# Router logits computed transposed, four tiles to a PSUM bank, with the context work rescheduled across the tile loop

A Trainium2 kernel in raw Bass, reviewed for correctness before it was run.

## The reference

~~~python
import numpy as np
import jax
import jax.numpy as jnp
def _softmax(x, axis=-1):
    return jax.nn.softmax(x, axis=axis)
def _gelu(x):
    return jax.nn.gelu(x, approximate=True)
def _silu(x):
    return jax.nn.silu(x)
def _sigmoid(x):
    return jax.nn.sigmoid(x)
def _layernorm(x, axis=-1, eps=1e-05):
    m = jnp.mean(x, axis=axis, keepdims=True)
    v = jnp.var(x, axis=axis, keepdims=True)
    return (x - m) / jnp.sqrt(v + eps)
def _scatter_add(tgt, idx, src, axis=0):
    return tgt.at[idx].add(src)
def _segment_sum(src, seg, n):
    return jax.ops.segment_sum(src, seg, n)
kernel_name = 'mk_flamingo_gated_d1_seqx_r2_9d30e7'
def setup_inputs(seed: int=0):
    np.random.seed(seed)
    _w = jnp.asarray
    def _rec_inputs():
        import jax
        import jax.numpy as jnp
        _rk = jax.random.key(seed)
        x = 0.5 + 0.2887 * jax.random.normal(jax.random.fold_in(_rk, 1), (4, 1024, 1024), jnp.float32)
        _lenS = 1024 - jax.random.randint(jax.random.fold_in(_rk, 7), (4,), 0, max(1, 1024 // 4) + 1, jnp.int32)
        _lenS2 = 1024 - jax.random.randint(jax.random.fold_in(_rk, 8), (4,), 0, max(1, 1024 // 4) + 1, jnp.int32)
        _ctx_512P = jax.random.normal(jax.random.fold_in(_rk, 11), (4, 16, 256), jnp.float32)
        _ctx_512c = jax.random.dirichlet(jax.random.fold_in(_rk, 511), 0.3 * jnp.ones((16,), jnp.float32), (4, 1024))
        _ctx_512t = jnp.einsum('bsk,bkd->bsd', _ctx_512c, _ctx_512P)
        _ctx_512t = _ctx_512t * jax.lax.rsqrt(jnp.mean(jnp.square(_ctx_512t)) + 1e-12) * 0.953939
        ctx_512 = 7.22013e-05 + 1.00017 * (_ctx_512t + 0.3 * jax.random.normal(jax.random.fold_in(_rk, 611), (4, 1024, 256), jnp.float32))
        _g = jax.random.normal(jax.random.fold_in(_rk, 9001), (2, 1), jnp.float32)
        _g = jnp.sign(_g) * jnp.maximum(jnp.abs(_g), 1.0) + (_g == 0) * 1.0
        g_xattn = _g[0]
        g_ffn = _g[1]
        return (x, ctx_512, g_xattn, g_ffn)
    x, ctx_512, g_xattn, g_ffn = _rec_inputs()
    def _L0_xattn_setup():
        import jax, jax.numpy as jnp
        import numpy as np
        P_ASEM = 0.6
        key = jax.random.key(seed)
        k1, k2, k3 = jax.random.split(key, 3)
        B, N, D = (8, 1024, 256)
        x = jax.random.normal(k1, (B, N, D), dtype=jnp.float32)
        adj = jax.random.uniform(k2, (B, N, N), dtype=jnp.float32)
        bound = 1.0 / np.sqrt(2 * D)
        W = jax.random.uniform(k3, (1, 2 * D), dtype=jnp.float32, minval=-bound, maxval=bound)
        b = jnp.zeros((1,), dtype=jnp.float32)
        return {'x': x, 'adj': adj, 'W': W, 'b': b}
    _L0_xattn_all = _L0_xattn_setup()
    _L0_xattn_in = {k: v for k, v in _L0_xattn_all.items() if k in ('W', 'b')}
    del _L0_xattn_all
    def _L0_ffn_setup():
        import jax, jax.numpy as jnp
        import numpy as np
        B, S, H, E = (4, 1024, 1024, 8)
        key = jax.random.key(seed)
        k_x, k_wg, k_w, k_b = jax.random.split(key, 4)
        x = jax.random.normal(k_x, (B, S, H), dtype=jnp.float32)
        wg = jax.random.normal(k_wg, (H, E), dtype=jnp.float32) * (1.0 / np.sqrt(H))
        W = jax.random.normal(k_w, (E, H, H), dtype=jnp.float32) * (1.0 / np.sqrt(H))
        b = jax.random.normal(k_b, (E, H), dtype=jnp.float32) * 0.01
        return {'x': x, 'wg': wg, 'W': W, 'b': b}
    _L0_ffn_all = _L0_ffn_setup()
    _L0_ffn_in = {k: v for k, v in _L0_ffn_all.items() if k in ('wg', 'W', 'b')}
    del _L0_ffn_all
    return {'x': x, 'ctx_512': ctx_512, 'g_xattn': g_xattn, 'g_ffn': g_ffn, 'L0_xattn_W': _L0_xattn_in['W'], 'L0_xattn_b': _L0_xattn_in['b'], 'L0_ffn_wg': _L0_ffn_in['wg'], 'L0_ffn_W': _L0_ffn_in['W'], 'L0_ffn_b': _L0_ffn_in['b']}
def reference(x, ctx_512, g_xattn, g_ffn, L0_xattn_W, L0_xattn_b, L0_ffn_wg, L0_ffn_W, L0_ffn_b):
    import jax
    import jax.numpy as jnp
    def _L0_xattn_ref(x, adj, W, b):
        import jax, jax.numpy as jnp
        import numpy as np
        P_ASEM = 0.6
        D = x.shape[-1]
        Wi = W[:, :D]
        Wj = W[:, D:]
        si = jnp.einsum('bnd,d->bn', x, Wi[0])
        sj = jnp.einsum('bnd,d->bn', x, Wj[0])
        xij = jax.nn.sigmoid(si[:, :, None] + sj[:, None, :] + b[0])
        return P_ASEM * xij + (1.0 - P_ASEM) * adj
    def _L0_ffn_ref(x, wg, W, b):
        import jax, jax.numpy as jnp
        import numpy as np
        B, S, H, E = (4, 1024, 1024, 8)
        Bv, Sv, Hv = x.shape
        Ev = W.shape[0]
        xt = x.reshape(-1, Hv)
        logits = xt @ wg
        probs = jax.nn.softmax(logits, axis=-1)
        idx = jnp.argmax(probs, axis=-1)
        gate = jnp.take_along_axis(probs, idx[:, None], axis=1)
        onehot = jax.nn.one_hot(idx, Ev, dtype=x.dtype)
        expert_out = jnp.einsum('nh,eoh->neo', xt, W) + b[None, :, :]
        combine = onehot * gate
        out = jnp.einsum('ne,neo->no', combine, expert_out)
        return out.reshape(Bv, Sv, Hv)
    x = x + jnp.tanh(g_xattn[0]) * _L0_xattn_ref(ctx_512, _layernorm(x, axis=-1), L0_xattn_W, L0_xattn_b)
    x = x + jnp.tanh(g_ffn[0]) * _L0_ffn_ref(_layernorm(x, axis=-1), L0_ffn_wg, L0_ffn_W, L0_ffn_b)
    return x
_drawn_inputs = setup_inputs
def setup_inputs(seed=0):
    import zlib
    import numpy as np
    out = dict(_drawn_inputs(seed))
    spreads = {}
    factors = {'L0_ffn_b': 8.0}
    for name, (base, spread) in spreads.items():
        noise = np.random.default_rng([zlib.crc32(name.encode()), seed]).standard_normal(out[name].shape)
        drawn = base * np.exp(spread * noise) if base else spread * noise
        out[name] = jnp.asarray(drawn.astype(out[name].dtype))
    for name, factor in factors.items():
        out[name] = (out[name] * factor).astype(out[name].dtype)
    return out
~~~

## The kernel before

This version passed the check below.

Parts that the change does not touch are left out, as marked.

~~~python
from contextlib import ExitStack
import numpy as np
import concourse.bass as bass
from concourse import mybir
P = 128
F32 = mybir.dt.float32
F32R = mybir.dt.float32r
BF16 = mybir.dt.bfloat16
U32 = mybir.dt.uint32
I32 = mybir.dt.int32
ALU = mybir.AluOpType
ACT = mybir.ActivationFunctionType
AX = mybir.AxisListType
MIX = 0.6
EPS = 1e-5
def build(nc, x, ctx, g_xattn, g_ffn, mix_w, mix_b, wg, W, bias, out):
    B, S, H = x.shape
    D = ctx.shape[2]
    E = W.shape[0]
    N = B * S
    T = N // P
    K = H // P
    DC = D // P
    TB = S // P
    RING = 4
    assert (K, TB, DC) == (8, 8, 2) and T % RING == 0
    SLOTS = (N + E * (P - 1)) // P + 1
    assert SLOTS % RING == 0
    TAB = SLOTS + RING
    HALF = 512
    KH = K // 2
    G = 2 * K
    WP = 4
    NOBODY = 2 * N
    META = 4
    CG = 4
    NCG = T // CG
# ... lines 38 to 40 left out
    x1_rows = nc.dram_tensor("x1_rows", [N, H], F32, kind="Internal").ap()
    x1_t = x1_rows.rearrange("(b p c) h -> b c p h", b=B, c=TB)
    tok_rows = nc.dram_tensor("tok_rows", [N, META], F32, kind="Internal").ap()
    def tile_of(rows, t):
        return rows[bass.ds(t // TB, 1), bass.ds(t % TB, 1)].rearrange("b c p h -> (b c p) h")
    def group_of(rows, g):
        return rows[bass.ds(g // 2, 1), bass.ds(g % 2, 1)].rearrange("b a p h -> (b a p) h")
    w_blocks = W.rearrange("e (j p) h -> e j p h", p=P)
    st = ExitStack()
    with st:
        def sb(name, shape, dt=F32, where=st):
            return where.enter_context(nc.sbuf_tensor(name, shape, dt))
        def sem(name):
            return st.enter_context(nc.semaphore(name))
        ident = sb("ident", [P, P])
        w_raw = sb("w_raw", [P, K, H])
        bias_bc = sb("bias_bc", [P, 2, H])
        meta_gat = sb("meta_gat", [P, RING, META])
        slot_row = sb("slot_row", [P, TAB], U32)
        gather_row = sb("gather_row", [P, RING], U32)
        scatter_row = sb("scatter_row", [P, RING], U32)
        n_filled = sb("n_filled", [1, 1], I32)
        slot_tab = sb("slot_tab", [1, 2, TAB], I32)
        zone1 = ExitStack()
        with zone1:
            x_in = sb("x_in", [P, RING, H], F32, zone1)
            ctx_in = sb("ctx_in", [P, 2, CG * D], F32, zone1)
            ctx_tr = sb("ctx_tr", [P, CG, DC, P], F32, zone1)
            x1_tr = sb("x1_tr", [P, K, P], F32, zone1)
            zone1_end = nc.sbuf_base
        x_gat = sb("x_gat", [P, RING, H])
        xn = sb("xn", [P, H])
        xt_hi = sb("xt_hi", [P, K, P], F32R)
        xt_lo = sb("xt_lo", [P, K, P], F32R)
        res = sb("res", [P, 2, H])
        assert zone1_end <= nc.sbuf_base
        zone2 = ExitStack()
        with zone2:
            sb("even_weights", [P, 2, K, H], F32, zone2)
            tiles_zone = ExitStack()
            with tiles_zone:
                x1 = sb("x1", [P, RING, H], F32, tiles_zone)
                sig = sb("sig", [P, 2, H], F32, tiles_zone)
                sj = sb("sj", [P, 2, P, TB], F32, tiles_zone)
                tiles_end = nc.sbuf_base
            lane_hot = sb("lane_hot", [P, T, P], F32, zone2)
            slot_hot = sb("slot_hot", [P, T, TAB], F32, zone2)
            slot_val = sb("slot_val", [P, T, TAB], F32, zone2)
            sb("gap", [P, (tiles_end - nc.sbuf_base) // 4], F32, zone2)
            def sa(name, shape, dt=F32):
                return sb(name, shape, dt, zone2)
            ones = sa("ones", [P, P])
            ones_bf = sa("ones_bf", [P, P], BF16)
# ... lines 94 to 97 left out
            gates = sa("gates", [P, 3])
            th = sa("th", [P, 2])
            c_sig = sa("c_sig", [P, 1])
            c_ln = sa("c_ln", [P, 1])
            half_b = sa("half_b", [P, 1])
            minus_half = sa("minus_half", [P, T])
            wg_sb = sa("wg_sb", [P, K, E])
            wg_mean = sa("wg_mean", [P, E])
            wg_c = sa("wg_c", [P, K, E])
            ln_raw = sa("ln_raw", [P, RING, 2, 6])
            ln_mv = sa("ln_mv", [P, RING, 2])
            ln_rs = sa("ln_rs", [P, RING, 4])
            ln_b = sa("ln_b", [P, RING])
            x1_raw = sa("x1_raw", [P, RING, 2, 6])
            si = sa("si", [P, T])
            mv_ring = sa("mv_ring", [P, RING, 2])
            x1_mv = sa("x1_mv", [P, T, 2])
            iota_lane = sa("iota_lane", [P, P])
            iota_slot = sa("iota_slot", [P, TAB])
            iota_full = sa("iota_full", [P, T])
            iota_pick = sa("iota_pick", [P, E])
            pick = sa("pick", [P, E, T])
            onehot = sa("onehot", [P, E, T], BF16)
            scaled = sa("scaled", [P, E, T])
            upto = sa("upto", [P, E, T])
            place = sa("place", [P, E, T])
            seg = sa("seg", [P, E, T])
            full = sa("full", [P, E, T])
            top = sa("top", [P, T])
            top_pick = sa("top_pick", [P, T])
            esum = sa("esum", [P, T])
# ... lines 129 to 133 left out
            tok = sa("tok", [P, T, META])
            n_slots = sa("n_slots", [P, E])
            slot_end = sa("slot_end", [P, E])
            slot_start = sa("slot_start", [P, E])
            first_slot = sa("first_slot", [1, E])
            cmp_a = sa("cmp_a", [1, TAB, E])
            cmp_b = sa("cmp_b", [1, TAB, E])
            tab_f = sa("tab_f", [1, 3, TAB])
            zone2_end = nc.sbuf_base
        wt = sb("wt", [P, 2, 2, K, H], F32R)
        assert zone2_end <= nc.sbuf_base
        bank = [st.enter_context(nc.psum_tensor(f"bank{i}", [P, HALF], F32)) for i in range(8)]
        out_ps = bank[0:2]
        xt_ps = bank[2:4]
        w_ps = bank[4:8]
        ctx_ps, sj_ps, si_ps, mean_ps, lg_ps = bank[0:2], bank[4], bank[5], bank[6], bank[7]
        rank_ps, total_ps = bank[0][:, 0:E * T], bank[0][:, E * T:2 * E * T]
        row_ps = bank[1]
        x_landed = [sem(f"x_landed{r}") for r in range(RING)]
        ctx_landed = [sem(f"ctx_landed{r}") for r in range(2)]
        x1_stored = [sem(f"x1_stored{r}") for r in range(RING)]
        w_landed = [sem(f"w_landed{j}") for j in range(K)]
        row_landed = [sem(f"row_landed{r}") for r in range(RING)]
        row_stored = [sem(f"row_stored{r}") for r in range(2)]
        meta_landed = [sem(f"meta_landed{r}") for r in range(RING)]
        gates_landed = sem("gates_landed")
        wcol_landed = sem("wcol_landed")
        wg_landed = sem("wg_landed")
        bias_landed = sem("bias_landed")
        tok_stored = sem("tok_stored")
        pool_step = sem("pool_step")
# ... lines 165 to 172 left out
        wgc_ready = sem("wgc_ready")
        ctx_turned = sem("ctx_turned")
        ctx_copied = sem("ctx_copied")
        sj_summed = sem("sj_summed")
        sj_ready = sem("sj_ready")
        sig_ready = sem("sig_ready")
        raw_ready = sem("raw_ready")
        mv_ready = sem("mv_ready")
        lin_ready = sem("lin_ready")
        x1_ready = sem("x1_ready")
        raw1_ready = sem("raw1_ready")
        mv1_ready = sem("mv1_ready")
        mv_kept = sem("mv_kept")
        x1_turned = sem("x1_turned")
        x1_copied = sem("x1_copied")
        logits_ready = sem("logits_ready")
        iotas_ready = sem("iotas_ready")
        onehot_ready = sem("onehot_ready")
        less_max = sem("less_max")
        rstd_ready = sem("rstd_ready")
        scaled_ready = sem("scaled_ready")
        exp_ready = sem("exp_ready")
        gate_ready = sem("gate_ready")
        ranks_ready = sem("ranks_ready")
        slots_ready = sem("slots_ready")
        hot_ready = sem("hot_ready")
        rows_summed = sem("rows_summed")
        rows_ready = sem("rows_ready")
        slots_told = sem("slots_told")
        w_turned = sem("w_turned")
        w_hi_ready = sem("w_hi_ready")
# ... lines 204 to 213 left out
        LAST = T // RING - 1
        CTX_LOOPS = NCG - 2
        Q = T // 4
        W0_FIRST, W0_SECOND = 2, 4
        @block.sync
        def _(sp):
# ... lines 220 to 223 left out
            sp.dma_start(gates[:, 2:3], mix_b.unsqueeze(0).to_broadcast([P, 1])).then_inc(gates_landed, 16)
            with nc.allow_non_contiguous_dma(reason="512 weights, once, as columns"):
                sp.dma_start(wcol[:, :], mix_w.rearrange("a (c p) -> p (a c)", p=P)).then_inc(wcol_landed, 16)
            for r in range(RING):
# ... lines 228 to 230 left out
            sp.dma_start(ctx_in[:, 0, :], group_of(ctx_t, 2)).then_inc(ctx_landed[0], 16)
            def tiles(i, ctx_par=None, more_x=True):
                for r in range(RING):
                    t = RING * i + r
# ... lines 235 to 238 left out
                    if r == 0 and ctx_par is not None:
                        sp.wait_ge(ctx_turned, i + 2)
                        sp.dma_start(ctx_in[:, ctx_par, :], group_of(ctx_t, i + 3)).then_inc(ctx_landed[ctx_par], 16)
                    if isinstance(i, int) and i >= LAST - 1:
                        j = RING * (i - LAST + 1) + r
# ... lines 244 to 259 left out
            def load_bias(e):
                sp.wait_ge(w_lo_ready, G * e + 1)
                sp.dma_start(bias_bc[:, bass.ds(e % 2, 1), :].rearrange("p a h -> p (a h)"),
                             bias[bass.ds(e, 1), :].to_broadcast([P, H])).then_inc(bias_landed, 16)
            load_weights(1)
            with sp.Fori(1, E - 1) as e:
# ... lines 266 to 269 left out
        def _(pool):
# ... lines 271 to 282 left out
            link(nc.gpsimd.affine_select(out=rank_f[:, :], in_=ones[:, :], compare_op=ALU.is_gt, fill=0.0,
                                         base=0, pattern=[[1, P]], channel_multiplier=-1))
            nc.gpsimd.tensor_scalar(rank_w[:, :], rank_f[:, :], -1.0, None, ALU.add).then_inc(masks_ready, 1)
            pool.wait_ge(scales_ready, 1)
            def settled(done, value):
                pool.wait_ge(done, value)
                pool.sem_inc(pool_passed, 1)
            def linear(t, r):
                first = steps[0] + 5 * t
                settled(mv_ready, t + 1)
                nc.gpsimd.tensor_scalar(ln_rs[:, r, 0:1], ln_mv[:, r, 1:2], EPS, None, ALU.add).then_inc(pool_step, 1)
                settled(pool_step, first + 1)
                nc.gpsimd.tensor_tensor(ln_rs[:, r, 1:2], ln_rs[:, r, 0:1], minus_half[:, 0:1],
# ... lines 296 to 299 left out
                settled(pool_step, first + 3)
                nc.gpsimd.tensor_scalar(ln_rs[:, r, 3:4], ln_rs[:, r, 2:3], 1.0, None, ALU.add).then_inc(pool_step, 1)
                nc.gpsimd.tensor_scalar(ln_b[:, r:r + 1], ln_mv[:, r, 0:1], ln_rs[:, r, 2:3], -1.0,
                                        ALU.mult, ALU.mult).then_inc(pool_step, 1)
# ... lines 304 to 314 left out
            nc.gpsimd.iota(row[:, :].rearrange("p (b c) -> p b c", c=TB), [[S, B], [1, TB]], base=-NOBODY,
                           channel_multiplier=TB, allow_small_or_imprecise_dtypes=True).then_inc(iotas_ready, 1)
            with pool.Fori(0, T // RING) as i:
                for r in range(RING):
# ... lines 319 to 324 left out
            link(nc.gpsimd.tensor_tensor(tok[:, :, 2], x1_mv[:, :, 0], rstd[:, :], ALU.mult))
            nc.gpsimd.tensor_scalar(tok[:, :, 2], tok[:, :, 2], -1.0, None, ALU.mult).then_inc(rstd_ready, 1)
            pool.wait_ge(less_max, 1)
            nc.gpsimd.tensor_tensor(scaled[:, :, :], scaled[:, :, :], rstd[:, :].unsqueeze(1).to_broadcast([P, E, T]),
# ... lines 329 to 337 left out
            def gather(t, r, nth):
                nc.gpsimd.tensor_copy(gather_row[:, r:r + 1], slot_row[:, bass.ds(t, 1)]).then_inc(pool_step, 1)
                settled(pool_step, base + nth + 1)
                nc.gpsimd.indirect_dma_start(
                    out=x_gat[:, r, :], out_offset=None, in_=x1_rows,
                    in_offset=bass.IndirectOffsetOnAxis(ap=gather_row[:, r:r + 1], axis=0),
                    bounds_check=N - 1, oob_is_err=False).then_inc(row_landed[r], 16)
                nc.gpsimd.indirect_dma_start(
                    out=meta_gat[:, r, :], out_offset=None, in_=tok_rows,
                    in_offset=bass.IndirectOffsetOnAxis(ap=gather_row[:, r:r + 1], axis=0),
                    bounds_check=N - 1, oob_is_err=False).then_inc(meta_landed[r], 16)
            def scatter(t, r, nth):
                nc.gpsimd.tensor_copy(scatter_row[:, r:r + 1], slot_row[:, bass.ds(t, 1)]).then_inc(pool_step, 1)
                settled(pool_step, base + nth + 1)
                nc.gpsimd.indirect_dma_start(
                    out=out_rows, out_offset=bass.IndirectOffsetOnAxis(ap=scatter_row[:, r:r + 1], axis=0),
                    in_=res[:, r % 2, :], in_offset=None,
                    bounds_check=N - 1, oob_is_err=False).then_inc(row_stored[r % 2], 16)
            AHEAD = RING - 1
            for r in range(AHEAD):
                gather(r, r, r)
            pool.wait_ge(slots_told, 1)
            with pool.Fori(0, SLOTS // RING) as i:
                for r in range(RING):
                    t = RING * i + r
                    kind = pool.value_load(slot_tab[0:1, 0, bass.ds(t, 1)], min_val=0, max_val=2)
                    with pool.If(kind > 0):
                        settled(res_ready[1], t)
                        gather(t + AHEAD, (r + AHEAD) % RING, AHEAD + 2 * t)
                        pool.wait_ge(res_ready[0], t + 1)
                        settled(res_ready[1], t + 1)
                        scatter(t, r, AHEAD + 2 * t + 1)
                    with pool.Else():
                        pool.nop()
            filled = pool.value_load(n_filled[0:1, 0:1], min_val=E, max_val=SLOTS - 1)
# ... lines 373 to 375 left out
        def _(act):
            act.wait_ge(gates_landed, 48)
            nc.scalar.activation(th[:, :], gates[:, 0:2], ACT.Tanh).then_inc(tanh_ready, 1)
            def ctx_copy(g):
                act.wait_ge(ctx_turned, g + 1)
                for b in range(2):
                    last = nc.scalar.activation(
                        ctx_tr[:, 2 * b:2 * b + 2, :, :].rearrange("p c d n -> p (c d n)"), ctx_ps[b][:, :], ACT.Copy)
                last.then_inc(ctx_copied, 1)
            def sj_copy(g):
                act.wait_ge(sj_summed, g + 1)
                nc.scalar.activation(
                    sj[:, bass.ds((g // 2) % 2, 1), :, bass.ds(CG * (g % 2), CG)].rearrange("p a n c -> p c (a n)"),
                    sj_ps[:, :].rearrange("p (c n) -> p c n", c=CG), ACT.Identity, bias=half_b[:, 0:1])
                nc.scalar.activation(si[:, bass.ds(CG * g, CG)], si_ps[:, 0:CG], ACT.Identity,
                                     bias=half_b[:, 0:1]).then_inc(sj_ready, 1)
            def sigmoid(t, r):
                act.wait_ge(sj_ready, 2 * (t // TB) + 2)
                nc.scalar.activation(
                    sig[:, r % 2, :], sj[:, bass.ds((t // TB) % 2, 1), :, :].rearrange("p a n c -> p (a n c)"),
                    ACT.Sigmoid, bias=si[:, bass.ds(t, 1)]).then_inc(sig_ready, 1)
            act.wait_ge(scales_ready, 1)
            for g in range(2):
                ctx_copy(g)
                sj_copy(g)
            sigmoid(0, 0)
            def tiles(i, more_ctx, last=False):
                for r in range(RING):
                    t = RING * i + r
                    if more_ctx and r == 0:
                        ctx_copy(i + 2)
                    if not (last and r == RING - 1):
                        act.wait_ge(x1_ready, t)
                        sigmoid(t + 1, (r + 1) % RING)
                    if more_ctx and r == 1:
                        sj_copy(i + 2)
                    for g in range(2):
                        act.wait_ge(x1_turned, 2 * t + g + 1)
                        nc.scalar.activation(x1_tr[:, KH * g:KH * (g + 1), :].rearrange("p k n -> p (k n)"),
                                             xt_ps[g][:, :], ACT.Copy).then_inc(x1_copied, 1)
            with act.Fori(0, CTX_LOOPS) as i:
                tiles(i, True)
            for i in range(CTX_LOOPS, LAST):
                tiles(i, False)
            tiles(LAST, False, last=True)
            def cut_high(e, g, par):
                act.wait_ge(w_turned, G * e + g + 1)
                j, kh = g // 2, g % 2
                nc.scalar.activation(
                    wt[:, bass.ds(par, 1), 0, KH * kh:KH * (kh + 1), P * j:P * (j + 1)]
                    .rearrange("p a k o -> p (a k) o"),
                    w_ps[g % WP][:, :].rearrange("p (k o) -> p k o", k=KH), ACT.Copy).then_inc(w_hi_ready, 1)
            def normalise(t, r):
                act.wait_ge(row_landed[r], 16 * ((t - r) // RING + 1))
                act.wait_ge(meta_landed[r], 16 * ((t - r) // RING + 1))
                nc.scalar.activation(xn[:, :], x_gat[:, r, :], ACT.Identity,
                                     bias=meta_gat[:, r, 2:3], scale=meta_gat[:, r, 1:2]).then_inc(xn_ready, 1)
            def xt_high(t, g, first=False):
                act.wait_ge(xt_turned[g], t + 1)
                if not first:
                    act.wait_ge(xt_used if g == 0 else sum_ready[1], t)
                nc.scalar.activation(xt_hi[:, KH * g:KH * (g + 1), :].rearrange("p k n -> p (k n)"),
                                     xt_ps[g][:, :], ACT.Copy).then_inc(xt_hi_ready[g], 1)
            for g in range(WP):
                cut_high(0, g, 0)
            act.wait_ge(scaled_ready, 1)
            nc.scalar.activation(scaled[:, :, :], scaled[:, :, :], ACT.Exp).then_inc(exp_ready, 1)
            for g in range(WP, 12):
# ... lines 444 to 447 left out
            for g in range(2):
                xt_high(0, g, first=True)
            act.wait_ge(slots_told, 1)
            with act.Fori(0, SLOTS // RING) as i:
                for r in range(RING):
                    t = RING * i + r
                    kind = act.value_load(slot_tab[0:1, 0, bass.ds(t, 1)], min_val=0, max_val=2)
                    with act.If(kind > 1):
                        e = act.value_load(slot_tab[0:1, 1, bass.ds(t, 1)], min_val=0, max_val=E - 1)
                        par = act.snap((e + 1) % 2)
                        normalise(t + 1, (r + 1) % RING)
                        for g in range(12):
# ... lines 460 to 473 left out
        def _(dve):
# ... lines 475 to 481 left out
            nc.vector.tensor_scalar(c_ln[:, :], th[:, 0:1], 1.0 - MIX, None, ALU.mult)
            nc.vector.tensor_scalar(half_b[:, :], gates[:, 2:3], 0.5, None, ALU.mult).then_inc(scales_ready, 1)
            dve.wait_ge(wcol_landed, 16)
            for c in range(DC):
                last = nc.vector.tensor_copy(wj_bc[:, c, :], wcol[:, DC + c:DC + c + 1].to_broadcast([P, P]))
            last.then_inc(wj_ready, 1)
            dve.wait_ge(mean_ready, 1)
            link(nc.vector.tensor_reduce(wg_mean[:, :], mean_ps[:, 0:K * E].rearrange("p (k e) -> p e k", k=K),
# ... lines 490 to 501 left out
            def moments(t, r):
                settled(raw_ready, t + 1)
                nc.vector.bn_aggr(ln_mv[:, r, :], ln_raw[:, r, :, :].rearrange("p a b -> p (a b)")).then_inc(mv_ready, 1)
            def tiles(i, last=False):
                for r in range(RING):
                    t = RING * i + r
# ... lines 508 to 523 left out
                dve.wait_ge(mv1_ready, RING * i + RING)
                nc.vector.tensor_copy(x1_mv[:, bass.ds(RING * i, RING), :], mv_ring[:, :, :]).then_inc(mv_kept, 1)
            for t in range(2):
                stats(t, t)
                moments(t, t)
            with dve.Fori(0, LAST) as i:
                tiles(i)
            tiles(LAST, last=True)
            def cut_low(e, g, par):
                dve.wait_ge(w_hi_ready, G * e + g + 1)
                j, kh = g // 2, g % 2
                where = wt[:, bass.ds(par, 1), :, KH * kh:KH * (kh + 1), P * j:P * (j + 1)]
                nc.vector.tensor_tensor(where[:, :, 1].rearrange("p a k o -> p (a k) o"),
                                        w_ps[g % WP][:, :].rearrange("p (k o) -> p k o", k=KH),
                                        where[:, :, 0].rearrange("p a k o -> p (a k) o").bitcast(F32),
                                        ALU.subtract).then_inc(w_lo_ready, 1)
            def mark(ins):
                steps[0] += 1
                ins.then_inc(dve_step, 1)
                return steps[0]
            def after(step):
                dve.wait_ge(dve_step, step)
            def by_token(ap):
                return ap.rearrange("p e t -> p t e")
            def per_token(ap):
                return ap.unsqueeze(1).to_broadcast([P, E, T])
            products = lg_ps[:, 0:E * T].rearrange("p (e t) -> p e t", e=E)
            link(nc.vector.memset(seg[:, :, :], 1.0))
            link(nc.vector.memset(seg[:, :, 0:1], 0.0))
            dve.wait_ge(logits_ready, T)
            link(nc.vector.reduce_max(top[:, :], by_token(products), AX.X))
            link(nc.vector.tensor_tensor(pick[:, :, :], products, per_token(top[:, :]), ALU.is_equal))
            dve.wait_ge(iotas_ready, 1)
            link(nc.vector.tensor_tensor(pick[:, :, :], pick[:, :, :],
                                         iota_pick[:, :].unsqueeze(2).to_broadcast([P, E, T]), ALU.mult))
            link(nc.vector.reduce_max(top_pick[:, :], by_token(pick[:, :, :]), AX.X))
            nc.vector.tensor_tensor(onehot[:, :, :], pick[:, :, :], per_token(top_pick[:, :]),
                                    ALU.is_equal).then_inc(onehot_ready, 1)
            nc.vector.tensor_tensor(scaled[:, :, :], products, per_token(top[:, :]), ALU.subtract).then_inc(less_max, 1)
            for g in range(W0_FIRST):
                cut_low(0, g, 0)
            dve.wait_ge(ranks_ready, 1)
            link(nc.vector.tensor_tensor_scan(upto[:, :, :].rearrange("p e t -> p (e t)"),
                                              seg[:, :, :].rearrange("p e t -> p (e t)"),
                                              total_ps, 0.0, ALU.mult, ALU.add))
# ... lines 569 to 580 left out
            link(nc.vector.tensor_tensor(place[:, :, :], place[:, :, :], onehot[:, :, :], ALU.mult))
            with nc.allow_low_precision("whole numbers below 2**13"):
                link(nc.vector.reduce_sum(pos[:, :], by_token(place[:, :, :]), AX.X))
            for r in range(RING):
                dve.wait_ge(x1_stored[r], 16 * (T // RING))
            link(nc.vector.tensor_scalar(slot[:, :], pos[:, :], 7, None, ALU.arith_shift_right))
            nc.vector.tensor_scalar(lane[:, :], pos[:, :], P - 1, None, ALU.bitwise_and).then_inc(slots_ready, 1)
            dve.wait_ge(exp_ready, 1)
            link(nc.vector.reduce_sum(esum[:, :], by_token(scaled[:, :, :]), AX.X))
            link(nc.vector.reciprocal(esum[:, :], esum[:, :]))
            dve.wait_ge(rstd_ready, 1)
            nc.vector.tensor_scalar(tok[:, :, 0], esum[:, :], th[:, 1:2], None, ALU.mult).then_inc(gate_ready, 1)
            link(nc.vector.tensor_tensor(slot_hot[:, :, :], iota_slot[:, :].unsqueeze(1).to_broadcast([P, T, TAB]),
                                         slot[:, :].unsqueeze(2).to_broadcast([P, T, TAB]), ALU.is_equal))
# ... lines 595 to 619 left out
            link(nc.vector.reduce_sum(tab_f[:, 0, :], cmp_a[:, :, :], AX.X))
            nc.vector.tensor_scalar(slot_tab[:, 1, :], tab_f[:, 0, :], -1.0, None, ALU.add).then_inc(slots_told, 1)
            def xt_low(t, g):
                dve.wait_ge(xt_hi_ready[g], t + 1)
                nc.vector.tensor_tensor(xt_lo[:, KH * g:KH * (g + 1), :].rearrange("p k n -> p (k n)"),
                                        xt_ps[g][:, :],
                                        xt_hi[:, KH * g:KH * (g + 1), :].rearrange("p k n -> p (k n)").bitcast(F32),
                                        ALU.subtract).then_inc(xt_ready[g], 1)
            def finish(i, r, t, h, par):
                cols = slice(HALF * h, HALF * (h + 1))
                if h == 0:
# ... lines 631 to 643 left out
            with dve.Fori(0, SLOTS // RING) as i:
                for r in range(RING):
                    t = RING * i + r
                    kind = dve.value_load(slot_tab[0:1, 0, bass.ds(t, 1)], min_val=0, max_val=2)
                    e = dve.value_load(slot_tab[0:1, 1, bass.ds(t, 1)], min_val=0, max_val=E - 1)
                    par = dve.snap(e % 2)
                    with dve.If(kind > 1):
                        nxt = dve.snap((e + 1) % 2)
                        dve.wait_ge(bias_landed, 16 * e + 16)
                        for g in range(8):
                            cut_low(e + 1, g, nxt)
                        finish(i, r, t, 0, par)
                        for g in range(8, 12):
                            cut_low(e + 1, g, nxt)
# ... lines 658 to 660 left out
                        xt_low(t + 1, 1)
                        finish(i, r, t, 1, par)
                    with dve.Else():
                        with dve.If(kind > 0):
                            dve.wait_ge(bias_landed, 16 * e + 16)
                            finish(i, r, t, 0, par)
                            for g in range(2):
                                xt_low(t + 1, g)
                            finish(i, r, t, 1, par)
                        with dve.Else():
                            dve.nop()
                        dve.nop()
        @block.tensor
        def _(pe):
            pe.wait_ge(masks_ready, 1)
            pe.wait_ge(wg_landed, 16)
            nc.tensor.matmul(mean_ps[:, 0:K * E], ones[:, :], wg_sb[:, :, :].rearrange("p k e -> p (k e)"),
                             start=True, stop=True).then_inc(mean_ready, 1)
            pe.wait_ge(wj_ready, 1)
            def turn_context(g, par):
                pe.wait_ge(ctx_landed[par], 16 * ((g - par) // 2 + 1))
                for c in range(CG):
                    for d in range(DC):
                        last = nc.tensor.transpose(ctx_ps[c // 2][:, P * (2 * (c % 2) + d):P * (2 * (c % 2) + d + 1)],
                                                   ctx_in[:, par, D * c + P * d:D * c + P * (d + 1)], ident[:, :])
                last.then_inc(ctx_turned, 1)
            def sum_context(g):
                pe.wait_ge(ctx_copied, g + 1)
                for d in range(DC):
                    nc.tensor.matmul(sj_ps[:, :].rearrange("p (c n) -> p c n", c=CG), wj_bc[:, d, :],
                                     ctx_tr[:, :, d, :], start=(d == 0), stop=(d == DC - 1))
                for c in range(CG):
                    for d in range(DC):
                        last = nc.tensor.matmul(si_ps[:, c:c + 1], ctx_tr[:, c, d, :], wcol[:, d:d + 1],
                                                start=(d == 0), stop=(d == DC - 1))
                last.then_inc(sj_summed, 1)
            for g in range(2):
                turn_context(g, g)
                pe.wait_ge(sj_ready, g)
                sum_context(g)
            pe.wait_ge(wgc_ready, 1)
            def tiles(i, ctx_par=None):
                for r in range(RING):
                    t = RING * i + r
                    if ctx_par is not None and r == 0:
                        turn_context(i + 2, ctx_par)
                    if ctx_par is not None and r == 1:
                        pe.wait_ge(sj_ready, i + 2)
                        sum_context(i + 2)
                    pe.wait_ge(x1_ready, t + 1)
                    for g in range(2):
                        for k in range(KH):
                            last = nc.tensor.transpose(xt_ps[g][:, P * k:P * (k + 1)],
                                                       x1[:, r, P * (KH * g + k):P * (KH * g + k + 1)], ident[:, :])
                        last.then_inc(x1_turned, 1)
                    pe.wait_ge(x1_copied, 2 * t + 2)
                    for k in range(K):
                        last = nc.tensor.matmul(
                            lg_ps[:, 0:E * T].rearrange("p (e t) -> p e t", e=E)[:, :, bass.ds(t, 1)]
                            .rearrange("p e a -> p (e a)"),
                            x1_tr[:, k, :], wg_c[:, k, :], start=(k == 0), stop=(k == K - 1))
                    last.then_inc(logits_ready, 1)
            with pe.Fori(0, CTX_LOOPS // 2) as ii:
                tiles(2 * ii, 0)
                tiles(2 * ii + 1, 1)
            for i in range(CTX_LOOPS, LAST + 1):
                tiles(i)
            def weight_group(e, g):
                j, kh = g // 2, g % 2
                if kh == 0:
                    pe.wait_ge(w_landed[j], 16 * e + 16)
                for k in range(KH):
                    c = KH * kh + k
                    last = nc.tensor.transpose(w_ps[g % WP][:, P * k:P * (k + 1)], w_raw[:, j, P * c:P * (c + 1)],
                                               ident[:, :])
                last.then_inc(w_turned, 1)
            def weight_groups(low, high):
                for g in range(low, high):
                    if g >= WP:
                        pe.wait_ge(w_lo_ready, g - WP + 1)
                    weight_group(0, g)
            pe.wait_ge(sj_ready, NCG)
            weight_groups(0, WP - 1)
            pe.wait_ge(onehot_ready, 1)
            hot = onehot[:, :, :].rearrange("p e t -> p (e t)")
            nc.tensor.matmul(rank_ps, rank_w[:, :], hot, start=True, stop=True)
            nc.tensor.matmul(total_ps, ones_bf[:, :], hot, start=True, stop=True).then_inc(ranks_ready, 1)
            pe.wait_ge(less_max, 1)
            weight_groups(WP - 1, WP + W0_FIRST)
            for q in range(4):
                pe.wait_ge(hot_ready, q + 1)
                for t in range(Q * q, Q * (q + 1)):
                    last = nc.tensor.matmul(row_ps[:, 0:TAB], lane_hot[:, t, :], slot_val[:, t, :],
                                            start=(t == 0), stop=(t == T - 1))
            last.then_inc(rows_summed, 1)
            weight_groups(WP + W0_FIRST, G)
            def turn(t):
                pe.wait_ge(xn_ready, t + 1)
                for g in range(2):
                    for k in range(KH):
                        last = nc.tensor.transpose(xt_ps[g][:, P * k:P * (k + 1)],
                                                   xn[:, P * (KH * g + k):P * (KH * g + k + 1)], ident[:, :])
                    last.then_inc(xt_turned[g], 1)
            def multiply(t, e, par, prepare):
                pe.wait_ge(w_lo_ready, G * e + G)
                for h in range(2):
# ... lines 767 to 769 left out
                    for k in range(K):
                        if h == 0 and k % KH == 0:
                            pe.wait_ge(xt_ready[k // KH], t + 1)
                        for n, (xs, part) in enumerate(((xt_hi, 0), (xt_hi, 1), (xt_lo, 0))):
                            last = nc.tensor.matmul(
                                out_ps[h][:, :], xs[:, k, :],
                                wt[:, bass.ds(par, 1), part, k, HALF * h:HALF * (h + 1)]
                                .rearrange("p a o -> p (a o)"),
                                start=(k == 0 and n == 0), stop=(k == K - 1 and n == 2))
                        if k == K - 1:
                            last.then_inc(sum_ready[h], 1)
                        if h == 1 and k == KH - 1:
                            last.then_inc(xt_used, 1)
                        if prepare:
                            g = K * h + k
# ... lines 785 to 800 left out
def kernel(**inputs):
# ... lines 802 to 806 left out
    for name in names:
        a = np.ascontiguousarray(inputs[name])
        arrays[f"in_{name}"] = a
        args.append(nc.dram_tensor(f"in_{name}", a.shape, mybir.dt.from_np(a.dtype), kind="ExternalInput").ap())
    shape = inputs["x"].shape
    args.append(nc.dram_tensor("out_x", shape, F32, kind="ExternalOutput").ap())
# ... lines 813 to 816 left out
~~~

## The change

The router product now keeps the eight-column `wg_c` stationary and streams the transposed tile `x1_tr` through it. Four tiles of logits collect in one bank as `[E, 512]`, ScalarE copies them out, and TensorE turns them back to token order once per ring. `x1_tr` and the new `lgt` are double-buffered. The context turn, `sj` and `si` work is spread over different tiles of the ring, so that TensorE has work while it waits for ScalarE's copies.

~~~diff
--- before.py
+++ after.py
@@ -65,9 +65,9 @@
         with zone1:
             x_in = sb("x_in", [P, RING, H], F32, zone1)
             ctx_in = sb("ctx_in", [P, 2, CG * D], F32, zone1)
             ctx_tr = sb("ctx_tr", [P, CG, DC, P], F32, zone1)
-            x1_tr = sb("x1_tr", [P, K, P], F32, zone1)
+            x1_tr = sb("x1_tr", [P, 2, K, P], F32, zone1)
             zone1_end = nc.sbuf_base
         x_gat = sb("x_gat", [P, RING, H])
         xn = sb("xn", [P, H])
         xt_hi = sb("xt_hi", [P, K, P], F32R)
@@ -109,8 +109,9 @@
             ln_rs = sa("ln_rs", [P, RING, 4])
             ln_b = sa("ln_b", [P, RING])
             x1_raw = sa("x1_raw", [P, RING, 2, 6])
             si = sa("si", [P, T])
+            lgt = sa("lgt", [E, 2, RING, P])
             mv_ring = sa("mv_ring", [P, RING, 2])
             x1_mv = sa("x1_mv", [P, T, 2])
             iota_lane = sa("iota_lane", [P, P])
             iota_slot = sa("iota_slot", [P, TAB])
@@ -145,9 +146,9 @@
         bank = [st.enter_context(nc.psum_tensor(f"bank{i}", [P, HALF], F32)) for i in range(8)]
         out_ps = bank[0:2]
         xt_ps = bank[2:4]
         w_ps = bank[4:8]
-        ctx_ps, sj_ps, si_ps, mean_ps, lg_ps = bank[0:2], bank[4], bank[5], bank[6], bank[7]
+        ctx_ps, sj_ps, lgt_ps, si_ps, mean_ps, lg_ps = bank[0:2], bank[4], bank[5], bank[6], bank[6], bank[7]
         rank_ps, total_ps = bank[0][:, 0:E * T], bank[0][:, E * T:2 * E * T]
         row_ps = bank[1]
         x_landed = [sem(f"x_landed{r}") for r in range(RING)]
         ctx_landed = [sem(f"ctx_landed{r}") for r in range(2)]
@@ -184,8 +185,10 @@
         mv1_ready = sem("mv1_ready")
         mv_kept = sem("mv_kept")
         x1_turned = sem("x1_turned")
         x1_copied = sem("x1_copied")
+        lgt_summed = sem("lgt_summed")
+        lgt_copied = sem("lgt_copied")
         logits_ready = sem("logits_ready")
         iotas_ready = sem("iotas_ready")
         onehot_ready = sem("onehot_ready")
         less_max = sem("less_max")
@@ -398,27 +401,35 @@
             for g in range(2):
                 ctx_copy(g)
                 sj_copy(g)
             sigmoid(0, 0)
-            def tiles(i, more_ctx, last=False):
+            def lgt_copy(i):
+                act.wait_ge(lgt_summed, RING * i + RING)
+                nc.scalar.activation(lgt[:, bass.ds(i % 2, 1), :, :].rearrange("e a t n -> e (a t n)"),
+                                     lgt_ps[0:E, :], ACT.Copy).then_inc(lgt_copied, 1)
+            def tiles(i, more_ctx, first=False, last=False):
                 for r in range(RING):
                     t = RING * i + r
-                    if more_ctx and r == 0:
-                        ctx_copy(i + 2)
                     if not (last and r == RING - 1):
                         act.wait_ge(x1_ready, t)
                         sigmoid(t + 1, (r + 1) % RING)
+                    if r == 0 and not first:
+                        lgt_copy(i - 1)
                     if more_ctx and r == 1:
+                        ctx_copy(i + 2)
+                    if more_ctx and r == 3:
                         sj_copy(i + 2)
                     for g in range(2):
                         act.wait_ge(x1_turned, 2 * t + g + 1)
-                        nc.scalar.activation(x1_tr[:, KH * g:KH * (g + 1), :].rearrange("p k n -> p (k n)"),
+                        nc.scalar.activation(x1_tr[:, r % 2, KH * g:KH * (g + 1), :].rearrange("p k n -> p (k n)"),
                                              xt_ps[g][:, :], ACT.Copy).then_inc(x1_copied, 1)
-            with act.Fori(0, CTX_LOOPS) as i:
+            tiles(0, True, first=True)
+            with act.Fori(1, CTX_LOOPS) as i:
                 tiles(i, True)
             for i in range(CTX_LOOPS, LAST):
                 tiles(i, False)
             tiles(LAST, False, last=True)
+            lgt_copy(LAST)
             def cut_high(e, g, par):
                 act.wait_ge(w_turned, G * e + g + 1)
                 j, kh = g // 2, g % 2
                 nc.scalar.activation(
@@ -549,9 +560,9 @@
                 return ap.unsqueeze(1).to_broadcast([P, E, T])
             products = lg_ps[:, 0:E * T].rearrange("p (e t) -> p e t", e=E)
             link(nc.vector.memset(seg[:, :, :], 1.0))
             link(nc.vector.memset(seg[:, :, 0:1], 0.0))
-            dve.wait_ge(logits_ready, T)
+            dve.wait_ge(logits_ready, T // RING)
             link(nc.vector.reduce_max(top[:, :], by_token(products), AX.X))
             link(nc.vector.tensor_tensor(pick[:, :, :], products, per_token(top[:, :]), ALU.is_equal))
             dve.wait_ge(iotas_ready, 1)
             link(nc.vector.tensor_tensor(pick[:, :, :], pick[:, :, :],
@@ -683,49 +694,67 @@
                     for d in range(DC):
                         last = nc.tensor.transpose(ctx_ps[c // 2][:, P * (2 * (c % 2) + d):P * (2 * (c % 2) + d + 1)],
                                                    ctx_in[:, par, D * c + P * d:D * c + P * (d + 1)], ident[:, :])
                 last.then_inc(ctx_turned, 1)
-            def sum_context(g):
+            def sum_sj(g):
                 pe.wait_ge(ctx_copied, g + 1)
                 for d in range(DC):
                     nc.tensor.matmul(sj_ps[:, :].rearrange("p (c n) -> p c n", c=CG), wj_bc[:, d, :],
                                      ctx_tr[:, :, d, :], start=(d == 0), stop=(d == DC - 1))
+            def sum_si(g):
                 for c in range(CG):
                     for d in range(DC):
                         last = nc.tensor.matmul(si_ps[:, c:c + 1], ctx_tr[:, c, d, :], wcol[:, d:d + 1],
                                                 start=(d == 0), stop=(d == DC - 1))
                 last.then_inc(sj_summed, 1)
             for g in range(2):
                 turn_context(g, g)
                 pe.wait_ge(sj_ready, g)
-                sum_context(g)
+                sum_sj(g)
+                sum_si(g)
             pe.wait_ge(wgc_ready, 1)
-            def tiles(i, ctx_par=None):
+            def router_by_token(i, par):
+                pe.wait_ge(lgt_copied, i + 1)
+                for r in range(RING):
+                    last = nc.tensor.transpose(
+                        lg_ps[:, 0:E * T].rearrange("p (e t) -> p e t", e=E)[:, :, bass.ds(RING * i + r, 1)]
+                        .rearrange("p e a -> p (e a)"),
+                        lgt[:, par, r, :], ident[0:E, 0:E])
+                last.then_inc(logits_ready, 1)
+            def tiles(i, par, more_ctx=True, first=False):
                 for r in range(RING):
                     t = RING * i + r
-                    if ctx_par is not None and r == 0:
-                        turn_context(i + 2, ctx_par)
-                    if ctx_par is not None and r == 1:
-                        pe.wait_ge(sj_ready, i + 2)
-                        sum_context(i + 2)
                     pe.wait_ge(x1_ready, t + 1)
                     for g in range(2):
                         for k in range(KH):
                             last = nc.tensor.transpose(xt_ps[g][:, P * k:P * (k + 1)],
                                                        x1[:, r, P * (KH * g + k):P * (KH * g + k + 1)], ident[:, :])
                         last.then_inc(x1_turned, 1)
+                    if more_ctx:
+                        if r == 0:
+                            turn_context(i + 2, par)
+                        if r == 1:
+                            pe.wait_ge(sj_ready, i + 2)
+                            sum_sj(i + 2)
+                        if r == 2:
+                            sum_si(i + 2)
+                    if r == 3 and not first:
+                        router_by_token(i - 1, 1 - par)
+                    if r == 0 and not first:
+                        pe.wait_ge(lgt_copied, i)
                     pe.wait_ge(x1_copied, 2 * t + 2)
                     for k in range(K):
-                        last = nc.tensor.matmul(
-                            lg_ps[:, 0:E * T].rearrange("p (e t) -> p e t", e=E)[:, :, bass.ds(t, 1)]
-                            .rearrange("p e a -> p (e a)"),
-                            x1_tr[:, k, :], wg_c[:, k, :], start=(k == 0), stop=(k == K - 1))
-                    last.then_inc(logits_ready, 1)
-            with pe.Fori(0, CTX_LOOPS // 2) as ii:
+                        last = nc.tensor.matmul(lgt_ps[0:E, P * r:P * (r + 1)], wg_c[:, k, :], x1_tr[:, r % 2, k, :],
+                                                start=(k == 0), stop=(k == K - 1))
+                    last.then_inc(lgt_summed, 1)
+            tiles(0, 0, first=True)
+            tiles(1, 1)
+            with pe.Fori(1, CTX_LOOPS // 2) as ii:
                 tiles(2 * ii, 0)
                 tiles(2 * ii + 1, 1)
             for i in range(CTX_LOOPS, LAST + 1):
-                tiles(i)
+                tiles(i, i % 2, more_ctx=False)
+            router_by_token(LAST, LAST % 2)
             def weight_group(e, g):
                 j, kh = g // 2, g % 2
                 if kh == 0:
                     pe.wait_ge(w_landed[j], 16 * e + 16)
@@ -739,8 +768,9 @@
                     if g >= WP:
                         pe.wait_ge(w_lo_ready, g - WP + 1)
                     weight_group(0, g)
             pe.wait_ge(sj_ready, NCG)
+            pe.wait_ge(lgt_copied, T // RING)
             weight_groups(0, WP - 1)
             pe.wait_ge(onehot_ready, 1)
             hot = onehot[:, :, :].rearrange("p e t -> p (e t)")
             nc.tensor.matmul(rank_ps, rank_w[:, :], hot, start=True, stop=True)
~~~

## The check

The check is the build for the chip, then a run in the instruction-level simulator with its race detector on. The run must end, and the outputs must be finite and agree with the reference within bounds. The ways it can end:

A. it passes
B. a data race: two accesses to the same memory (SBUF, PSUM or DRAM) that nothing orders, a PSUM bank conflict among them
C. a semaphore race: a wait that different increments can meet, or an increment or clear that is not ordered with a wait and can change what the wait sees
D. deadlock or hang: instructions wait on each other for ever, whether the build finds the cycle, the simulator stops, or the run times out
E. NaN or inf turns up in an output or on the way
F. wrong values: finite, but they differ from the reference by more than the check allows
G. a read of memory that was never written or still holds another tile's data, or an access out of bounds
H. the build refuses the kernel: no space, an operand or instruction that the hardware rules do not allow, or a check of the builder such as low-precision accumulation
I. the chip stops the program with an error

## The review, before the run

**PSUM bank 6, now shared by `mean_ps` and `si_ps` (least trust).** The new line is `ctx_ps, sj_ps, lgt_ps, si_ps, mean_ps, lg_ps = bank[0:2], bank[4], bank[5], bank[6], bank[6], bank[7]`.
- TensorE writes `mean_ps[:, 0:K * E]`, which is columns 0–63. VectorE reads them in the `wg_mean` `tensor_reduce` after `dve.wait_ge(mean_ready, 1)`.
- `sum_si(0)` then writes `si_ps[:, 0:4]` of the same bank. Before it, TensorE waits on `wj_ready`, `ctx_landed`, `sj_ready >= 0` and `ctx_copied >= 1`.
- VectorE raises `wj_ready` before it reads the mean. ScalarE's `ctx_copy(0)` depends only on `scales_ready`, which is earlier still, and on `ctx_turned`.
- The wait that would cover the read, `pe.wait_ge(wgc_ready, 1)`, stands after both startup groups.

No chain of semaphores therefore orders the read before the write. The bytes overlap, and the Trainium skill's PSUM page asks for ordering by bank and quadrant in any case. The previous version was clean because `si_ps` had bank 5 to itself. In practice the read probably finishes first, but a happens-before detector objects regardless.

**ScalarE order of `sigmoid` against `sj_copy`.** `sigmoid(t)` waits for `sj_ready >= 2 * (t // TB) + 2`.
- Startup gives 2, and `tiles(0)` at `r == 3` gives 3.
- In `tiles(1)` at `r == 3`, t = 7, so `sigmoid(8, 0)` comes first and waits for 4.
- The fourth increment is `sj_copy(3)`, a few lines later on the same engine: `if more_ctx and r == 3: sj_copy(i + 2)`.

ScalarE would wait for its own later instruction for ever. The old code did `sj_copy` at `r == 1`, two tiles earlier. This is a certain hang if the run gets that far. It comes at tile 7, while the bank 6 conflict comes in the startup groups.

**`lgt_ps`, bank 5.** Each tile's eight-matmul group closes before the next opens, so a `start` does not break an open sum. The next ring's first write waits `pe.wait_ge(lgt_copied, i)`. Weight groups reuse the bank only after `pe.wait_ge(lgt_copied, T // RING)`. Safe.

**`lgt`.** `lgt_copy(i)` needs `lgt_summed >= 4i + 4`. TensorE reaches that after `router_by_token(i - 2)`, which read the same half. Safe.

**`lg_ps`.** `router_by_token` runs for rings 0–6 inside `tiles`, then for LAST. That is eight increments, matching `dve.wait_ge(logits_ready, T // RING)`. The transposes overwrite disjoint strided columns. Safe.

**`x1_tr` and `xt_ps`.** `x1_turned` for tile t follows the matmuls of tile t-1 on TensorE. `x1_copied >= 2t + 2` precedes the next overwrite of `xt_ps`. Safe.

**Context buffers.** `ctx_ps` is refilled after `ctx_copied` for the previous group. `ctx_tr` is refilled after the previous `sum_si`, by TensorE order through `ctx_turned`. `sj_ps` and later `si_ps` writes follow `pe.wait_ge(sj_ready, i + 2)`. Safe apart from the startup case above.

**Space.** Zone 1 is now 16 + 8 + 4 + 8 = 36 KiB, and the tensors laid over it are 16 + 4 + 4 + 4 + 8 = 36 KiB, so the assert holds with equality. `lgt` adds 4 KiB to zone 2, about 117 KiB in all under the 128 KiB of `wt`. The larger `x1_tr` overlays `res`, which is written only after later TensorE sums. Safe.

**Shapes and loops.** The transpose takes `[8, 128]` with `ident[0:E, 0:E]` to `[128, 8]`. TensorE unrolls rings 0 and 1, loops over 2–5, then runs 6 and 7. ScalarE unrolls ring 0, loops over 1–5, then runs 6 and 7. The trips agree, and every value read has been written.

**Numerics.** The fp32 products are the same as before, followed by an identity transpose.

Two real faults are present. The unordered bank 6 access executes first, so a detector that stops at the access reports it; one that reports only at the end would show the hang.

A 2%, B 55%, C 1%, D 39%, E 0.5%, F 0.5%, G 0.5%, H 1%, I 0.5%

Forecast: B

## The result

The version failed with a data race.

~~~text
PsumBankConflict: PSUM bank conflict (core 0): PE WRITE(bank6) and the earlier DVE READ(bank6) both use PSUM bank 6, partitions 0-31, and nothing orders them: the earlier instruction is DVE instruction #6 and engine PE is only synchronized with DVE instructions through #5. Two engines may not access one 2048-byte PSUM bank within the same 32-partition quadrant at the same time, reads included and whether or not their bytes overlap (here partitions 0-127 on DVE and 0-127 on PE): the bank is one single-ported RAM per partition and the hardware does not arbitrate. On trn2 the NEFF runs to completion and NRT reports TRAINIUM_NC_ERROR_TYPE_PSUM_COLLISION (NRT_EXEC_COMPLETED_WITH_ERR, code 1004), a colliding read can return corrupted data and a colliding Activation or DVE write is mostly dropped; measured for every pairing of a PE write, an Activation read or write and a DVE read or write in one block, clean across quadrants and across banks. Order the two with a semaphore wait, or put them on different banks. (neuron-cc's scheduler fences such pairs, in a pass concourse does not run; Tile serializes the accesses to each PSUM bank.)
Prior Instruction I-2293 : DVE TensorReduce wait:S[mean_ready]>=1 out=[dt.float32@wg_mean_set:[[8, 128], [1, 8]]] in=[dt.float32@bank6_set:[[512, 128], [1, 8], [8, 8]]] op=AluOpType.add axis=AxisListType.X  update:S[dve_step]++1
Current Instruction I-4178 :  PE Matmult out=[dt.float32@bank6_set:[[512, 128], [1, 1]]] in=[dt.float32@wcol_set:[[4, 128], [1, 1]], dt.float32@ctx_tr_set:[[1024, 128], [1, 128]]] start_tensor_calc=True stop_tensor_calc=False tile_size=(128, 128) tile_position=(0, 0) 
Prior Instruction Traceback:
  File
~~~

## The repair

A later version passed the same check. Against the failing version:

~~~diff
--- before.py
+++ after.py
@@ -141,19 +141,19 @@
             cmp_b = sa("cmp_b", [1, TAB, E])
             tab_f = sa("tab_f", [1, 3, TAB])
             zone2_end = nc.sbuf_base
         wt = sb("wt", [P, 2, 2, K, H], F32R)
         assert zone2_end <= nc.sbuf_base
         bank = [st.enter_context(nc.psum_tensor(f"bank{i}", [P, HALF], F32)) for i in range(8)]
         out_ps = bank[0:2]
         xt_ps = bank[2:4]
         w_ps = bank[4:8]
-        ctx_ps, sj_ps, lgt_ps, si_ps, mean_ps, lg_ps = bank[0:2], bank[4], bank[5], bank[6], bank[6], bank[7]
+        ctx_ps, sj_ps, lgt_ps, si_ps, mean_ps, lg_ps = bank[0:2], bank[4], bank[5], bank[6], bank[5], bank[7]
         rank_ps, total_ps = bank[0][:, 0:E * T], bank[0][:, E * T:2 * E * T]
         row_ps = bank[1]
         x_landed = [sem(f"x_landed{r}") for r in range(RING)]
         ctx_landed = [sem(f"ctx_landed{r}") for r in range(2)]
         x1_stored = [sem(f"x1_stored{r}") for r in range(RING)]
         w_landed = [sem(f"w_landed{j}") for j in range(K)]
         row_landed = [sem(f"row_landed{r}") for r in range(RING)]
         row_stored = [sem(f"row_stored{r}") for r in range(2)]
         meta_landed = [sem(f"meta_landed{r}") for r in range(RING)]
@@ -403,27 +403,27 @@
                 sj_copy(g)
             sigmoid(0, 0)
             def lgt_copy(i):
                 act.wait_ge(lgt_summed, RING * i + RING)
                 nc.scalar.activation(lgt[:, bass.ds(i % 2, 1), :, :].rearrange("e a t n -> e (a t n)"),
                                      lgt_ps[0:E, :], ACT.Copy).then_inc(lgt_copied, 1)
             def tiles(i, more_ctx, first=False, last=False):
                 for r in range(RING):
                     t = RING * i + r
+                    if more_ctx and r == 3:
+                        sj_copy(i + 2)
                     if not (last and r == RING - 1):
                         act.wait_ge(x1_ready, t)
                         sigmoid(t + 1, (r + 1) % RING)
                     if r == 0 and not first:
                         lgt_copy(i - 1)
                     if more_ctx and r == 1:
                         ctx_copy(i + 2)
-                    if more_ctx and r == 3:
-                        sj_copy(i + 2)
                     for g in range(2):
                         act.wait_ge(x1_turned, 2 * t + g + 1)
                         nc.scalar.activation(x1_tr[:, r % 2, KH * g:KH * (g + 1), :].rearrange("p k n -> p (k n)"),
                                              xt_ps[g][:, :], ACT.Copy).then_inc(x1_copied, 1)
             tiles(0, True, first=True)
             with act.Fori(1, CTX_LOOPS) as i:
                 tiles(i, True)
             for i in range(CTX_LOOPS, LAST):
                 tiles(i, False)
@@ -709,22 +709,22 @@
             for g in range(2):
                 turn_context(g, g)
                 pe.wait_ge(sj_ready, g)
                 sum_sj(g)
                 sum_si(g)
             pe.wait_ge(wgc_ready, 1)
             def router_by_token(i, par):
                 pe.wait_ge(lgt_copied, i + 1)
                 for r in range(RING):
-                    last = nc.tensor.transpose(
+                    last = nc.tensor.matmul(
                         lg_ps[:, 0:E * T].rearrange("p (e t) -> p e t", e=E)[:, :, bass.ds(RING * i + r, 1)]
                         .rearrange("p e a -> p (e a)"),
-                        lgt[:, par, r, :], ident[0:E, 0:E])
+                        lgt[:, par, r, :], ident[0:E, 0:E], start=True, stop=True)
                 last.then_inc(logits_ready, 1)
             def tiles(i, par, more_ctx=True, first=False):
                 for r in range(RING):
                     t = RING * i + r
                     pe.wait_ge(x1_ready, t + 1)
                     for g in range(2):
                         for k in range(KH):
                             last = nc.tensor.transpose(xt_ps[g][:, P * k:P * (k + 1)],
                                                        x1[:, r, P * (KH * g + k):P * (KH * g + k + 1)], ident[:, :])
~~~

## Which parts matter

Each of these was run through the same check:

- the repair without its part at lines 718 to 721 (from `last = nc.tensor.transpose(`) of the failing version: passed the check
- only the part of the repair at lines 150 to 150 (from `ctx_ps, sj_ps, lgt_ps, si_ps, mean_ps, lg_ps = bank[0:2], bank[4], ban`) of the failing version: deadlocked ("DeadlockException: Deadlock detected! / simulate(): machine quiescent with 37 timeline(s) still parked — deadlock: /   core 0 I-2320: parked on SemWait { wait: SyncWait { sync_type: semaphore, id: 147, ant_name: Some("sig_ready"), wait_mode: sem_ge_reg, wait_value: None, wait_reg: Some("DVE_tmp_2317") }, receive_overhead_ns: 11 }")
- the repair without its part at lines 412 to 412 (from `if not (last and r == RING - 1):`) of the failing version: deadlocked ("DeadlockException: Deadlock detected! / simulate(): machine quiescent with 6 timeline(s) still parked — deadlock: /   core 0 I-1129: parked on SemWait { wait: SyncWait { sync_type: semaphore, id: 155, ant_name: Some("x1_turned"), wait_mode: sem_ge_reg, wait_value: None, wait_reg: Some("Activation_tmp_1126") }, receive_overhead_ns: 8 }")
- the repair without its part at lines 419 to 420 (from `if more_ctx and r == 3:`) of the failing version: failed with a data race ("RaceCondition: Single-core race (core 0) / WRITE(sj) without proper synchronization with prior op WRITE(sj) which is Activation instruction #22, but this WRITE is only synchronized with Activation instructions through #18. / Prior Instruction I-1001 : ACT Activation wait:S[sj_summed]>=3 out=[dt.float32@sj_set+1024:[[2048, 128], [1, 4], [8, 128]]] in=[dt.float32@bank4_set:[[512, 128], [1, 512]], dt.float32@half_b_set:[[1, 128], [1, 1]], 1, 0] func=ActivationFunctionType.Identity ")
- only the part of the repair at lines 412 to 412 (from `if not (last and r == RING - 1):`) of the failing version: failed with a data race, as before
- only the part of the repair at lines 419 to 420 (from `if more_ctx and r == 3:`) of the failing version: failed with a data race, as before

## Why

**The fault.** The change gives bank 5 to the new `lgt_ps` and moves `si_ps` onto `mean_ps`'s bank: `ctx_ps, sj_ps, lgt_ps, si_ps, mean_ps, lg_ps = bank[0:2], bank[4], bank[5], bank[6], bank[6], bank[7]`. Before it, `si_ps` was bank 5 and `mean_ps` bank 6.

**The order of events.**
- TensorE writes `mean_ps`, raises `mean_ready` and waits on `wj_ready`.
- VectorE makes the `wj_bc` copies, raises `wj_ready`, and only then reads bank 6 in the `wg_mean` reduction.
- In the startup loop TensorE passes `ctx_landed`, `sj_ready >= 0` and `ctx_copied >= 1`, and `sum_si(0)` writes bank 6.
- Of VectorE's semaphores, ScalarE has itself waited only on `scales_ready` by `ctx_copy(0)`, which is older than `wj_ready`; its wait on `ctx_turned` brings nothing that TensorE did not already know.

So TensorE knows VectorE's progress as far as the `wj_bc` copies. That fits the message: the reduction is DVE #6, and PE is synchronised "only … through #5". The named matmul reads `wcol` and `ctx_tr` with `start_tensor_calc=True stop_tensor_calc=False`, which is `sum_si` at `d == 0`. `pe.wait_ge(wgc_ready, 1)` stands after the startup loop, too late to help.

**A second fault behind it.** With only the bank line repaired, the kernel deadlocked.
- ScalarE runs `sigmoid(t + 1, ...)` before `sj_copy(i + 2)` at `r == 3`.
- At i = 1, t = 7, so `sigmoid(8, 0)` waits for `sj_ready >= 2 * 1 + 2 = 4`.
- Startup gave 2 and ring 0 gave 1, so the count is 3. The fourth increment is `sj_copy(3)`, later in the same engine's code.

ScalarE, the waiter, is also the holder. The printed wait on `sig_ready` uses a VectorE register, which fits VectorE being starved of that sigmoid. Only one of the 37 parked timelines is printed.

**What the repair does.** `mean_ps` moves to bank 5, beside `lgt_ps`. The first `lgt_ps` write is in `tiles`, after `pe.wait_ge(wgc_ready, 1)`. This is a cure: the reuse of the bank now stands behind a wait. The line that raises `wgc_ready` is left out, but the passing run agrees that it covers the reduction.

Moving `sj_copy` above `sigmoid` cures the deadlock, and both halves of the move are needed.
- Without the insertion there is no `sj_copy` in the rings. TensorE stops at `pe.wait_ge(sj_ready, i + 2)` for i = 1, and ScalarE parks on `x1_turned`, as printed.
- Without the deletion `sj_copy` runs twice for one group. The race between two writes of `sj`, at `sj_summed >= 3`, is `sj_copy(2)` repeated.

Either half alone left the bank conflict as before.

Replacing `nc.tensor.transpose` by `nc.tensor.matmul` in `router_by_token` has nothing to do with either failure: the repair without it passed.

**Not settled.** Moving the `wgc_ready` wait ahead of the startup groups might also order the read; not run.

## On a chip

Yes, it could do harm: the skill's PSUM page says that a TensorE write meeting a VectorE read in one bank and quadrant raises `PSUM_COLLISION`, ends with status 1004 and can corrupt the read, here `wg_mean`. Nothing shown says whether the two would overlap in time on a chip; in the simulator the read came first. The deadlock behind it rests on ScalarE's own code order, so it would hang there too.

## The review in hindsight

The review was right, and the run confirmed it on the exact pair. The deciding step was to list every wait that TensorE passes before `sum_si(0)` and ask how far each one carries VectorE. It saw that "VectorE raises `wj_ready` before it reads the mean" and that the `wgc_ready` wait "stands after both startup groups".

It also found the second fault by counting `sj_ready` to 3 against a wait for 4 at tile 7. The run with only the bank line repaired deadlocked, as that count requires.

It passed the transposes into `lg_ps` as safe, and the repair without its matmul replacement confirms that.

One small weakness: 39% on the hang was generous. The review had itself placed the conflict in the startup groups, before any ring, and the tool reported it there.

## What to carry to other kernels

When PSUM banks are dealt out afresh, list for each newly shared bank the last read of the old tenant and the first write of the new one, and find the wait that carries that very read to the writer. A semaphore that the reading engine raises before the read does not count, and disjoint columns would not help either.

When a producer is moved later within an engine's loop, compare it with every wait on its semaphore in the same engine's code, at the trip where the wait's threshold steps up. After the first fault is found, keep counting: here a deadlock stood behind the race.
